# A change to a kernel

A Trainium2 kernel in Tile. Each change is traced through the code before it is run; then its result is given, and at the end why.

## The reference

~~~python
import numpy as np
import jax
import jax.numpy as jnp
def _softmax(x, axis=-1):
    return jax.nn.softmax(x, axis=axis)
def _gelu(x):
    return jax.nn.gelu(x, approximate=True)
def _silu(x):
    return jax.nn.silu(x)
def _sigmoid(x):
    return jax.nn.sigmoid(x)
def _layernorm(x, axis=-1, eps=1e-5):
    m = jnp.mean(x, axis=axis, keepdims=True)
    v = jnp.var(x, axis=axis, keepdims=True)
    return (x - m) / jnp.sqrt(v + eps)
def _scatter_add(tgt, idx, src, axis=0):
    return tgt.at[idx].add(src)
def _segment_sum(src, seg, n):
    return jax.ops.segment_sum(src, seg, n)
kernel_name = 'mk_conv_preact_d2_conv_nchw384_d61436'
def setup_inputs(seed: int = 0):
    np.random.seed(seed)
    _w = jnp.asarray
    def _rec_inputs():
        import jax
        import jax.numpy as jnp
        _gk = jax.random.key(seed)
        x = -0.0003483 + 1 * jax.random.normal(jax.random.fold_in(_gk, 1), (1, 384, 192, 192), jnp.float32)
        return x
    x = _rec_inputs()
    def _L0_conv_setup():
        import jax, jax.numpy as jnp
        import numpy as np
        from jax import lax
        DIM = 384
        HEADS = 8
        DS = 2
        def _topk_softmax(attn, kk):
            idx = lax.top_k(attn, kk)[1]
            mask = jax.nn.one_hot(idx, attn.shape[-1], dtype=attn.dtype).sum(-2)
            return jax.nn.softmax(jnp.where(mask > 0, attn, -jnp.inf), axis=-1)
        key = jax.random.key(seed)
        ks = jax.random.split(key, 6)
        d = DIM
        x = jax.random.normal(ks[0], (1, d, 192, 192), jnp.float32)
        w_qkv = jax.random.normal(ks[1], (3 * d, d), jnp.float32) * 0.02
        b_qkv = jnp.zeros((3 * d,), jnp.float32)
        w_dw = jax.random.normal(ks[2], (3 * d, 1, 3, 3), jnp.float32) * 0.1
        b_dw = jnp.zeros((3 * d,), jnp.float32)
        w_proj = jax.random.normal(ks[3], (d, d), jnp.float32) * 0.02
        b_proj = jnp.zeros((d,), jnp.float32)
        temperature = jnp.ones((HEADS, 1, 1), jnp.float32)
        a1 = jnp.array([0.2], jnp.float32)
        a2 = jnp.array([0.2], jnp.float32)
        a3 = jnp.array([0.2], jnp.float32)
        a4 = jnp.array([0.2], jnp.float32)
        return {'x': x, 'w_qkv': w_qkv, 'b_qkv': b_qkv, 'w_dw': w_dw, 'b_dw': b_dw, 'w_proj': w_proj, 'b_proj': b_proj, 'temperature': temperature, 'a1': a1, 'a2': a2, 'a3': a3, 'a4': a4}
    _L0_conv_all = _L0_conv_setup()
    _L0_conv_in = {k: v for k, v in _L0_conv_all.items() if k in ('w_qkv', 'b_qkv', 'w_dw', 'b_dw', 'w_proj', 'b_proj', 'temperature', 'a1', 'a2', 'a3', 'a4', )}
    del _L0_conv_all
    def _L1_conv_setup():
        import jax, jax.numpy as jnp
        import numpy as np
        STRIDE = 1
        PAD = 3
        def _dwconv(x, w, stride, pad):
            C = x.shape[1]
            return jax.lax.conv_general_dilated(x, w, window_strides=(stride, stride), padding=[(pad, pad), (pad, pad)], dimension_numbers=('NCHW', 'OIHW', 'NCHW'), feature_group_count=C)
        key = jax.random.key(seed)
        k1, k2 = jax.random.split(key)
        x = jax.random.normal(k1, (16, 384, 64, 64), dtype=jnp.float32)
        k_sz = 7
        fan_out = 1 * k_sz * k_sz
        std = np.sqrt(2.0 / fan_out).astype(np.float32)
        weight = jax.random.normal(k2, (384, 1, k_sz, k_sz), dtype=jnp.float32) * std
        return {'x': x, 'weight': weight}
    _L1_conv_all = _L1_conv_setup()
    _L1_conv_in = {k: v for k, v in _L1_conv_all.items() if k in ('weight', )}
    del _L1_conv_all
    return {
        "x": x,
        "L0_conv_w_qkv": _L0_conv_in["w_qkv"],
        "L0_conv_b_qkv": _L0_conv_in["b_qkv"],
        "L0_conv_w_dw": _L0_conv_in["w_dw"],
        "L0_conv_b_dw": _L0_conv_in["b_dw"],
        "L0_conv_w_proj": _L0_conv_in["w_proj"],
        "L0_conv_b_proj": _L0_conv_in["b_proj"],
        "L0_conv_temperature": _L0_conv_in["temperature"],
        "L0_conv_a1": _L0_conv_in["a1"],
        "L0_conv_a2": _L0_conv_in["a2"],
        "L0_conv_a3": _L0_conv_in["a3"],
        "L0_conv_a4": _L0_conv_in["a4"],
        "L1_conv_weight": _L1_conv_in["weight"],
    }
def reference(x, L0_conv_w_qkv, L0_conv_b_qkv, L0_conv_w_dw, L0_conv_b_dw, L0_conv_w_proj, L0_conv_b_proj, L0_conv_temperature, L0_conv_a1, L0_conv_a2, L0_conv_a3, L0_conv_a4, L1_conv_weight):
    import jax
    import jax.numpy as jnp
    def _L0_conv_ref(x, w_qkv, b_qkv, w_dw, b_dw, w_proj, b_proj, temperature, a1, a2, a3, a4):
        import jax, jax.numpy as jnp
        import numpy as np
        from jax import lax
        DIM = 384
        HEADS = 8
        DS = 2
        def _topk_softmax(attn, kk):
            idx = lax.top_k(attn, kk)[1]
            mask = jax.nn.one_hot(idx, attn.shape[-1], dtype=attn.dtype).sum(-2)
            return jax.nn.softmax(jnp.where(mask > 0, attn, -jnp.inf), axis=-1)
        b, c, h, w = x.shape
        qkv = jnp.einsum('bchw,oc->bohw', x, w_qkv) + b_qkv[None, :, None, None]
        hs, ws = (h // DS, w // DS)
        qkv = qkv.reshape(b, 3 * c, hs, DS, ws, DS).max(axis=(3, 5))
        qkv = lax.conv_general_dilated(qkv, w_dw, (1, 1), 'SAME', feature_group_count=3 * c, dimension_numbers=('NCHW', 'OIHW', 'NCHW'))
        qkv = qkv + b_dw[None, :, None, None]
        q, k, v = jnp.split(qkv, 3, axis=1)
        hw = hs * ws
        C = c // HEADS
        q = q.reshape(b, HEADS, C, hw)
        k = k.reshape(b, HEADS, C, hw)
        v = v.reshape(b, HEADS, C, hw)
        q = q / jnp.clip(jnp.linalg.norm(q, axis=-1, keepdims=True), 1e-12)
        k = k / jnp.clip(jnp.linalg.norm(k, axis=-1, keepdims=True), 1e-12)
        attn = jnp.einsum('bhcn,bhdn->bhcd', q, k) * temperature[None]
        out = _topk_softmax(attn, C // 2) @ v * a1 + _topk_softmax(attn, C * 2 // 3) @ v * a2 + _topk_softmax(attn, C * 3 // 4) @ v * a3 + _topk_softmax(attn, C * 4 // 5) @ v * a4
        out = out.reshape(b, c, hs, ws)
        out = jax.nn.gelu(out, approximate=False)
        out = jnp.repeat(jnp.repeat(out, DS, axis=2), DS, axis=3)
        out = jnp.einsum('bchw,oc->bohw', out, w_proj) + b_proj[None, :, None, None]
        return out
    def _L1_conv_ref(x, weight):
        import jax, jax.numpy as jnp
        import numpy as np
        STRIDE = 1
        PAD = 3
        def _dwconv(x, w, stride, pad):
            C = x.shape[1]
            return jax.lax.conv_general_dilated(x, w, window_strides=(stride, stride), padding=[(pad, pad), (pad, pad)], dimension_numbers=('NCHW', 'OIHW', 'NCHW'), feature_group_count=C)
        w_sym = (weight + jnp.rot90(weight, k=1, axes=(2, 3)) + jnp.rot90(weight, k=2, axes=(2, 3)) + jnp.rot90(weight, k=3, axes=(2, 3))) * 0.25
        return _dwconv(x, w_sym, STRIDE, PAD)
    def _gn(v, G=32, eps=1e-5):
        B_, C_, H_, W_ = v.shape
        g = v.reshape(B_, G, C_ // G, H_, W_)
        m = jnp.mean(g, axis=(2, 3, 4), keepdims=True)
        s = jnp.var(g, axis=(2, 3, 4), keepdims=True)
        return ((g - m) / jnp.sqrt(s + eps)).reshape(v.shape)
    def _ln_c(v, eps=1e-6):
        m = jnp.mean(v, axis=1, keepdims=True)
        s = jnp.var(v, axis=1, keepdims=True)
        return (v - m) / jnp.sqrt(s + eps)
    def _ln_t(v, eps=1e-5):
        m = jnp.mean(v, axis=-1, keepdims=True)
        s = jnp.var(v, axis=-1, keepdims=True)
        return (v - m) / jnp.sqrt(s + eps)
    def _to_tokens(v):
        B_, C_, H_, W_ = v.shape
        return v.reshape(B_, C_, H_ * W_).transpose(0, 2, 1)
    def _from_tokens(t, like):
        B_, C_, H_, W_ = like.shape
        return t.transpose(0, 2, 1).reshape(B_, C_, H_, W_)
    x = x + _L0_conv_ref(_gn(x), L0_conv_w_qkv, L0_conv_b_qkv, L0_conv_w_dw, L0_conv_b_dw, L0_conv_w_proj, L0_conv_b_proj, L0_conv_temperature, L0_conv_a1, L0_conv_a2, L0_conv_a3, L0_conv_a4)
    x = x + _L1_conv_ref(_gn(x), L1_conv_weight)
    return x
~~~

## The kernel

This version passes the check below. Parts that the changes do not touch are left out, as marked.

~~~python
from contextlib import ExitStack
import concourse.bass as bass
import concourse.tile as tile
from concourse import mybir
from concourse.masks import make_identity
from concourse._compat import with_exitstack
F32 = mybir.dt.float32
AF = mybir.ActivationFunctionType
ALU = mybir.AluOpType
AX = mybir.AxisListType
P = 128
C = 384
KT = C // P
O3 = 3 * C
CT = O3 // P
HW = 192
PS = HW // 2
HEADS = 8
HC = C // HEADS
KKS = (HC // 2, HC * 2 // 3, HC * 3 // 4, HC * 4 // 5)
GROUPS = 32
GC = C // GROUPS
PR = 4
NB = PS // PR
# ... lines 25 to 32 left out
MEET = [
    [
        dt
        for dt in range(KT)
        if any(
            (TURN + ct * P + j) % C // HC in range(dt * P // HC, ((dt + 1) * P - 1) // HC + 1)
# ... lines 39 to 49 left out
KS = 7
TR = 32
NT = HW // TR
ED = 8
# ... lines 54 to 77 stand in the diff
@with_exitstack
def conv_preact_d2(
    ctx: ExitStack,
    tc: tile.TileContext,
    x: bass.AP,
    wqkvT: bass.AP,
    bqkv: bass.AP,
    wdw: bass.AP,
    bdw: bass.AP,
    wprojT: bass.AP,
    bproj: bass.AP,
    temp: bass.AP,
    a1: bass.AP,
    a2: bass.AP,
    a3: bass.AP,
    a4: bass.AP,
    w7: bass.AP,
    out: bass.AP,
):
    nc = tc.nc
    PSUM = bass.MemoryType.PSUM
    xv = x.rearrange("(t p) n -> p t n", p=P)
    const = ctx.enter_context(tc.tile_pool(name="const", bufs=1))
# ... lines 101 to 106 stand in the diff
    nc.vector.memset(ones, 1.0)
    halfneg = const.tile([P, KT], F32, name="halfneg")
    nc.vector.memset(halfneg, -0.5)
    halfpos = const.tile([P, 2 * KT], F32, name="halfpos")
    nc.vector.memset(halfpos, 0.5)
    gsel = const.tile([P, KT, C], F32, name="gsel")
    nc.gpsimd.memset(gsel, 1.0)
    for kt in range(KT):
        g = gsel[:, kt, :].rearrange("p (g j) -> p g j", j=GC)
        nc.gpsimd.affine_select(
            out=g, in_=g, compare_op=ALU.is_ge, fill=0.0, base=kt * P,
            pattern=[[-GC, GROUPS], [0, GC]], channel_multiplier=1,
        )
        nc.gpsimd.affine_select(
            out=g, in_=g, compare_op=ALU.is_ge, fill=0.0, base=GC - 1 - kt * P,
            pattern=[[GC, GROUPS], [0, GC]], channel_multiplier=-1,
        )
    hsel = const.tile([HEADS, C], F32, name="hsel")
    nc.gpsimd.memset(hsel, 1.0)
    hv = hsel.rearrange("p (g j) -> p g j", j=HC)
    nc.gpsimd.affine_select(
        out=hv, in_=hv, compare_op=ALU.is_equal, fill=0.0, base=0,
# ... lines 129 to 151 left out
    w7s = const.tile([P, KT, KS, KS], F32, name="w7s")
# ... lines 153 to 175 left out
        for kt in range(KT):
# ... lines 177 to 192 left out
    def along_free(dst, src, pool, name, tag=None, pin=lambda ins: ins):
# ... lines 194 to 204 left out
    ROW = (NT + 2) * (PS + 2)
    def row_tiles(pool, name, n):
        t = pool.tile([P, n * KT * ROW], F32, name=name)
        rows = [
# ... lines 209 to 212 left out
    vrows, rowbuf = row_tiles(rowp, "rows", 3)
# ... lines 214 to 243 left out
    spots = [rowbuf[:, k * 512 : (k + 1) * 512] for k in range(3 * KT * ROW // 512)]
# ... lines 245 to 252 left out
    keep = tc.keep_in_program_order
    with tc.tile_pool(name="stp", bufs=1) as stp, tc.tile_pool(name="xsp", bufs=5) as xsp:
# ... lines 255 to 314 left out
        mids = stp.tile([P, KT + 1], F32, name="mids0")
# ... lines 316 to 353 left out
        for kt in range(TWO):
            normed(kt, total(f"gs0_{kt}", 2, terms[kt]), mids[:, kt : kt + 1])
        for kt in range(TWO):
# ... lines 357 to 359 left out
        for lo, hi in ((0, 2 * C), (2 * C, O3)):
            for kt in range(TWO):
                nc.scalar.mul(wq[:, kt, lo:hi], wq[:, kt, lo:hi], rstd0[:, kt : kt + 1])
        def begin(i):
            b, ct, g = begun_qk[i]
            ps = next(large)
            rows = held[b].rearrange("p t (r c) -> p t r c", c=HW)
# ... lines 367 to 380 left out
        kt = TWO
        mid = mids[:, kt : kt + 1]
# ... lines 383 to 404 left out
        stats0, settled = normed(kt, ps, mid)
# ... lines 406 to 426 left out
    with tc.issue_after(loaded):
        whole = (C - TURN) // P
# ... lines 429 to 431 left out
        over = C - TURN - whole * P
        nc.sync.dma_start(wp[0:over, whole], wprojT[C - over :])
        nc.sync.dma_start(wp[over:P, whole], wprojT[0:TURN])
    sumd = const.tile([P, CT], F32, name="sumd")
    with tc.issue_after(settled):
        nc.vector.tensor_reduce(sumd, wd, AX.X, ALU.add)
    negb = const.tile([P, CT], F32, name="negb")
    bdb = const.tile([P, CT], F32, name="bdb")
    def fill(dst, ct, *shape):
# ... lines 441 to 443 left out
        src = ones[:, 0:n]
        if len(shape) == 2:
            src = src.rearrange("p (a b) -> p a b", b=shape[1])
        nc.scalar.mul(dst, src, negb[:, ct : ct + 1])
    def row_borders(tiles):
        for ct, t in enumerate(tiles):
# ... lines 450 to 456 stand in the diff
    def image_rows(ct, b, t0, nt):
        return bass.AP(
            x.tensor,
            x.offset + (ct * P * HW + t0 * TR + b * RB) * HW,
            [[HW * HW, P], [TR * HW, nt], [1, RB * HW]],
        )
    def convolve(i, t0, ct, xb, pin):
        b, rows = order[i], place(i)
        o = (2 * KT + ct) * P
        ps = pv.tile([P, UT, 512], F32, name=f"pv{b}_{t0}_{ct}", tag="pv")
        for u in range(UT):
            for kt in range(KT):
                pin(
                    nc.tensor.matmul(
                        ps[:, u, 0 : RB * HW], wq[:, kt, o : o + P], xb[:, u, kt, :],
# ... lines 472 to 474 left out
        pin(
            nc.vector.tensor_reduce(
                rows[ct][:, 1 + t0 : 1 + t0 + UT, 1 : PS + 1],
                ps[:, :, 0 : RB * HW].rearrange("p u (a w b) -> p u w a b", a=2, b=2),
                AX.XY,
# ... lines 480 to 483 left out
    def depthwise_v(i, ct, dys, pin=lambda ins: ins):
        b = order[i % NBC]
        if (i, ct) not in vbs:
            tag = f"vlast{i}" if i >= NBC - 1 else "vb"
            vbs[i, ct] = vp.tile(
                [P, NT, PS], F32, name=f"vb{i}_{ct}", tag=tag, bufs=KT if i >= NBC - 1 else 2 * KT
            )
        dst = vbs[i, ct]
        for dy in dys:
            r = b + dy - 1
            t0 = 1 + r // NBC
            rows = place(i + dy - 1)[ct]
            for j in range(3):
                src = rows[:, t0 : t0 + NT, j : j + PS]
                w = wd[:, 2 * KT + ct, 3 * dy + j : 3 * dy + j + 1]
                if (i, ct) in begun:
                    pin(nc.vector.scalar_tensor_tensor(dst, src, w, dst, ALU.mult, ALU.add))
                else:
                    begun.add((i, ct))
                    pin(
                        nc.vector.tensor_scalar(
                            dst, src, w, bdb[:, 2 * KT + ct : 2 * KT + ct + 1], ALU.mult, ALU.add
                        )
                    )
    with ExitStack() as bx:
        padp = bx.enter_context(tc.tile_pool(name="padp", bufs=1))
        qkp = bx.enter_context(tc.tile_pool(name="qkp", bufs=5))
# ... lines 511 to 516 stand in the diff
                keep(
                    nc.gpsimd.tensor_copy(
                        bass.AP(
                            g.tensor,
                            g.offset + (GP + ED - 1) * ED,
                            [g.ap[0], [ED, KS], [GP * ED, KS], [GP * ED + 1, ED]],
                        ),
                        w7s[:, kt].unsqueeze(3).to_broadcast([P, KS, KS, ED]),
# ... lines 525 to 527 left out
                cs = slice(kt * P, (kt + 1) * P)
                for i in range(1, WIN - 1):
                    f = row_of(i)
                    for k in range(2):
                        keep(nc.gpsimd.dma_start(
                            wt[k, f : f + ED, cs].rearrange("f c n -> c f n"),
                            bass.AP(
                                g.tensor,
                                g.offset + (k * GP * ED + i - 1) * ED,
                                [g.ap[0], [GP * ED, ED], [1, ED * ED]],
                            ),
                        ))
                    if i % 2 == 0:
                        yield
# ... lines 542 to 547 stand in the diff
                            wt[b, f : f + ED, cs].rearrange("f c n -> c f n"),
                            z.rearrange("p (f n) -> p f n", f=ED),
                        )
        rings = [
# ... lines 552 to 555 left out
        def pinned(ins):
            keep(ins)
            while ins.ins.engine == mybir.EngineType.PE and between and next(between[0], between) is between:
                between.pop(0)
            return ins
        def pooled(b, ct, xb, taps):
            rows = xb.rearrange("p t (r c) -> p t r c", c=HW)
            t = ring[ct]
            r0 = 1 + b % 3 * PR
            for g in range(3):
                begun, there = sums_qk.pop((b, ct, g), (None, False))
                ps = begun
                if not there:
                    ps = next(large)
                    if begun is not None:
                        nc.scalar.copy(ps, begun)
# ... lines 572 to 601 left out
        def bordered(b, ct):
            t = ring[ct]
            row = slice(1, PS + 1)
# ... lines 605 to 610 left out
        def depthwise(b, ct, dst, pin):
            r0 = b % 3 * PR
            acc = sum_bank(b)[:, 0:C].rearrange("p (r c) -> p r c", c=PS)
            for tap in range(9):
                i, j = divmod(tap, 3)
                src = ring[ct][:, r0 + i : r0 + i + PR, j : j + PS]
# ... lines 617 to 692 left out
        def transposed(b, ct, dst):
# ... lines 694 to 700 left out
            flat = dst.rearrange("p h w -> p (h w)")
# ... lines 702 to 706 left out
            waiting.append(squared(b, ct, flat))
# ... lines 708 to 714 left out
        def unit(b, ct, tap):
# ... lines 716 to 718 left out
            dst = begun_dw[b, ct]
            flat = dst.rearrange("p h w -> p (h w)")
            r0 = b % 3 * PR
            i, j = divmod(tap, 3)
            src = ring[ct][:, r0 + i : r0 + i + PR, j : j + PS]
# ... lines 724 to 730 left out
            else:
                part = parts[turn_of_part % len(parts)]
# ... lines 733 to 749 left out
        def summed_up():
            for b in range(1, NB):
                for ct in (1, 2, 3, 5):
                    dst = begun_dw.pop((b, ct))
                    r0 = b % 3 * PR
                    acc = sum_bank(b)[:, 0:C].rearrange("p (r c) -> p r c", c=PS)
                    before = dst
                    for tap in range(AHEAD_TAPS[ct], 9):
                        i, j = divmod(tap, 3)
                        src = ring[ct][:, r0 + i : r0 + i + PR, j : j + PS]
# ... lines 760 to 791 left out
        flat = more.rearrange("p k n -> p (k n)")
# ... lines 793 to 857 left out
        for b in range(2):
            xb = held.pop(b)
            for ct in range(2 * KT):
                dst, taps = None, iter(())
                if b > 0:
                    dst = qkp.tile([P, PR, PS], F32, name=f"qk{b}_{ct}", tag="qk")
# ... lines 864 to 890 left out
        def share(n):
            b, pair, half = groups[n]
            product(bank_of(n), combos[:, pair, 0], mixes[half][:, 2], True)
            keep(nc.scalar.copy(shared5[n % 2], bank_of(n)[:, 0:HN]))
        def base(n):
            b, pair, half = groups[n]
            product(bank_of(n), wq_of(0, 2 * pair), block_of(xbs[b], 0, 0, half), True)
            keep(nc.scalar.copy((bank_b0, bank_b1)[n % 2][:, 0:HN], bank_of(n)[:, 0:HN]))
        def second(n):
            b, pair, half = groups[n]
# ... lines 901 to 918 left out
        for n, (b, pair, half) in enumerate(groups):
# ... lines 920 to 982 left out
            r0 = 1 + b % 3 * PR
            wide = added.rearrange("p k (h w e) -> p k h w e", w=PS // 2, e=2)
# ... lines 985 to 996 left out
        later = [u for s in range(3) for u in units_of(NB, s)]
# ... lines 998 to 1042 left out
    def attention(ap):
# ... lines 1044 to 1049 left out
        for i, (mt, r0, r1, h) in enumerate(PIECES):
# ... lines 1051 to 1059 left out
        after = ap.tile([P, HH], F32, name="after")
# ... lines 1061 to 1071 left out
        before, behind = [ap.tile([P, KT, HC], F32, name=n) for n in ("before", "behind")]
# ... lines 1073 to 1098 left out
        top = ap.tile([P, KT], F32, name="top")
# ... lines 1100 to 1118 left out
        for i, kk in enumerate(KKS):
# ... lines 1120 to 1125 left out
        flat = em.rearrange("p i t c -> p (i t) c")
# ... lines 1127 to 1136 left out
        for i, (mt, r0, r1, h) in enumerate(PIECES):
# ... lines 1138 to 1140 left out
        for dt in range(KT):
            lo, hi = dt * P // HC * HC, ((dt + 1) * P - 1) // HC * HC + HC
# ... lines 1143 to 1165 left out
        for kt in range(KT):
# ... lines 1167 to 1196 left out
    ysum = const.tile([P, KT, NBC, 2], F32, name="ysum")
    sqsum = const.tile([P, KT, NBC, 2], F32, name="sqsum")
    mid1 = const.tile([P, KT], F32, name="mid1")
    negmid = const.tile([P, KT], F32, name="negmid")
    gp = dx.enter_context(tc.tile_pool(name="gp", bufs=1))
    yp = dx.enter_context(tc.tile_pool(name="yp", bufs=3))
# ... lines 1203 to 1209 stand in the diff
    def attend(i, pin=lambda ins: ins):
        b = order[i % NBC]
        vb = [vbs.pop((i, ct)).rearrange("p t c -> p (t c)") for ct in range(KT)]
        gl = gp.tile([P, KT, PBC], F32, name=f"gl{b}", tag="gl")
        for h in range(2):
            for ct in range(KT):
                dts = MEET[ct]
                ps = ptr.tile([P, C], F32, name=f"po{b}_{ct}_{h}", tag="tr")
# ... lines 1218 to 1228 left out
    sdv = sd.rearrange("(r p) c n -> r c p n", p=ED)
    def dve_keep(ins):
        return keep(ins) if ins.ins.engine == mybir.EngineType.DVE else ins
# ... lines 1232 to 1253 left out
    def load_r(i, ot):
        if i == NBC - 1:
            return xvs[:, :, ot]
        xr = xp2.tile([P, NT, RB * HW], F32, name=f"xr{order[i % NBC]}_{ot}", tag="xr")
        nc.sync.dma_start(xr, image_rows(ot, order[i % NBC], 0, NT))
        return xr
    def residual(i, ot, y, xr, pin):
        b = order[i % NBC]
        flat = sxs[(i * KT + ot) % len(sxs)]
        xq = xr.rearrange("p t (a j e) -> p a t j e", a=RB, e=ED)
        for a in range(RB):
            for e in (1, 0):
# ... lines 1266 to 1272 stand in the diff
                        y,
                        ALU.add,
                    )
# ... lines 1276 to 1281 left out
            nc.vector.tensor_tensor(m, m, chmean[:, ot : ot + 1], ALU.add)
            nc.vector.tensor_scalar_mul(negmid[:, ot : ot + 1], m, -1.0)
        for a in range(RB):
# ... lines 1285 to 1291 stand in the diff
                )
            )
            if a == 0:
# ... lines 1295 to 1310 stand in the diff
    spare = [(NBC, ct, dy) for ct in range(KT) for dy in (1, 2)]
    spare += [(NBC - 1, ct, 2) for ct in range(KT)]
    spare += [()] * (NBC - AHEAD - 1 - len(spare)) + [(NBC - 1, 0, 0)]
    for i in range(AHEAD, NBC):
# ... lines 1315 to 1345 left out
    for j, dys in ((NBC - 2, (2,)), (NBC - 1, (0, 1))):
        for ct in range(KT):
            depthwise_v(j, ct, dys[1:] if (j, ct) == (NBC - 1, 0) else dys, keep)
    before = [()] * KT
    for j in range(NBC - 2, NBC + 1):
        gl = attend(j, keep)
        after = []
        for ot in range(KT):
# ... lines 1354 to 1359 left out
            if (j, ot) == (NBC - 2, 1):
                for ct in range(KT):
                    depthwise_v(NBC, ct, (0,), keep)
        before = after
# ... lines 1364 to 1367 left out
    psx.close()
    with ExitStack() as ex_:
        fixed = ex_.enter_context(tc.tile_pool(name="fixed", bufs=1))
# ... lines 1371 to 1394 stand in the diff
        def queue(n):
            engine = nc.sync if n < 2 else nc.scalar
            return lambda dst, src: keep(engine.dma_start(dst, src))
        def load_w(n):
            w = wbufs[n % len(wbufs)]
            queue(n)(
                w.rearrange("p b c n -> p b (c n)"), wt[:, :, span(n)].rearrange("b k c n -> k b (c n)")
            )
# ... lines 1403 to 1419 stand in the diff
            mains[n] = load_main(n)
        mv1 = const.tile([P, KT, 2], F32, name="mv1")
        yt = const.tile([P, KT], F32, name="yt")
        nc.vector.tensor_reduce(yt, ysum.rearrange("p t b h -> p t (b h)"), AX.X, ALU.add)
        nc.vector.scalar_tensor_tensor(
            mv1[:, :, 0], yt, 1.0 / (PS * PS), chmean, ALU.mult, ALU.add
        )
        nc.vector.tensor_reduce(mv1[:, :, 1], sqsum.rearrange("p t b h -> p t (b h)"), AX.X, ALU.add)
        nc.vector.tensor_tensor(yt, mv1[:, :, 0], mid1, ALU.subtract)
        nc.vector.tensor_tensor(yt, yt, yt, ALU.mult)
        nc.vector.scalar_tensor_tensor(
            mv1[:, :, 1], mv1[:, :, 1], 1.0 / (HW * HW), yt, ALU.mult, ALU.subtract
        )
        mean1 = const.tile([P, KT], F32, name="mean1")
        rstd1 = const.tile([P, KT], F32, name="rstd1")
        def busy(ps, n):
            for _ in range(n):
                keep(nc.tensor.matmul(ps[:, 0:H], wp[:, 0, 0:P], wp[:, 1, 0:H], start=True, stop=True))
        with tc.tile_pool(name="gps1", bufs=1, space=PSUM) as gps:
            ps = over_groups(gps, mid1.unsqueeze(2), 1, "gs_mid1")
            gmid = const.tile([P, KT], F32, name="gmid")
            nc.vector.tensor_scalar_mul(gmid, ps[:, :, 0], 1.0 / GC)
            busy(gps.tile([P, 512], F32, name="busy"), 16)
            ps = over_groups(gps, about(mv1, gmid, "1"), 2, "gs1")
            norm_of(ps, gmid, mean1, rstd1, "1")
# ... lines 1445 to 1466 stand in the diff
            keep(nc.vector.tensor_scalar_mul(dg, ident, src[:, kt : kt + 1]))
            return dg
        def along(dst, src, kt):
            ps = pc.tile([P, 2, 512], F32, name=f"al{kt}", tag="pc")
# ... lines 1471 to 1494 stand in the diff
        off1 = const.tile([P, KT], F32, name="off1")
# ... lines 1496 to 1554 stand in the diff
        def swapped(n, apart):
            res = outp.tile([P, NT, RQ, HW], F32, name=f"res{n}", tag="res")
            for k in range(NT):
                keep(
                    nc.vector.transpose(
                        res[:, k].rearrange("p r (j q) -> p j r q", q=ED)[:, :, ::-1],
# ... lines 1561 to 1573 stand in the diff
            if n + 2 < steps:
# ... lines 1575 to 1582 stand in the diff
            for q in range(CB // 2):
                ps = pc.tile([P, 2, 512], F32, name=f"pc{n}_{q}", tag="pc")
# ... lines 1585 to 1597 stand in the diff
                c = n * CB + 2 * q
                o = n % 2 * CB + 2 * q
                src = ps[:, :, 0 : 2 * NT * NJ].rearrange("p k (t n) -> p k t n", t=NT)
                dst = apart[:, :, o : o + 2].rearrange("p t k n -> p k t n")
                if q == 3:
                    keep(nc.vector.tensor_scalar_mul(dst, src, rb[:, c : c + 1]))
                else:
# ... lines 1605 to 1622 stand in the diff
                swapping = swapped(n // 2, apart)
        for _ in swapping:
            pass
# ... lines 1626 to 1675 left out
~~~

## The check

Each version is built for the chip and then run in the instruction-level simulator with its race detector on. The run must end, and the outputs must be finite and agree with the reference within bounds. A version can fail by a data race, a semaphore race, a deadlock, NaN or inf, wrong values, a read of memory that it has not written, or a refusal by the build. The simulator fills memory that was never written with NaN and refuses most reads of bytes that still belong to an earlier tile. Tile gives a tile its slot at its first write; tiles of one tag take their slots in the order in which the code first writes them, while other ready work may be reordered; a deadlock over slots is found when the kernel is built.

## Change 1, to the kernel above

~~~diff
--- before.py
+++ after.py
@@ -54,24 +54,25 @@
 NJ = HW // ED
 JP = NJ + 1
 STRIPS = NT * JP
-PLACES = {1: 0, 2: STRIPS, 3: 2 * STRIPS, 0: 3 * STRIPS, 4: 3 * STRIPS + JP}
-SLOTS = 4 * NT + 1
-FIRST_ROW, LAST_ROW = 3 * NT, 4 * NT
+PITCH = 160
+PLACES = {1: 0, 2: PITCH, 3: 2 * PITCH, 0: 3 * PITCH, 4: 3 * PITCH + JP}
+RUN = 3 * PITCH + STRIPS + JP + 1
+FIRST, LAST = PLACES[0], PLACES[0] + STRIPS
 TURNS = ((1, 2), (3, 0))
-RUN = SLOTS * JP
 HALO = KS // 2
 Q = 32
 RQ = Q // ED
 WIN = 2 * ED
 GP = 3 * ED - 3
 ONE = (WIN - 1) * ED
+ROWS = 6
 def row_of(i):
-    return (0, 2, 1, 3)[i // RQ] * Q + i % RQ * ED
+    return (1, 2, 0, 3)[i // RQ] * Q + i % RQ * ED
 RB = 2
 NBC = TR // RB
 PBC = NT * PS
 UT = 2
-FIRST = NBC - 3
+AT_FIRST = NBC - 3
 CB = 8
 CO = 16
 Z = 512
@@ -101,6 +102,7 @@
     dram = ctx.enter_context(tc.tile_pool(name="dram", bufs=1, space=bass.MemoryType.DRAM))
     sd = dram.tile([ED * ED, C, RUN], F32, name="sd")
     wt = dram.tile([2, P, C, ED * ED], F32, name="wt")
+    marks = dram.tile([ROWS, RUN], F32, name="marks")
     ident = const.tile([P, P], F32, name="ident")
     make_identity(nc, ident)
     ones = const.tile([P, P], F32, name="ones")
@@ -450,7 +452,7 @@
             fill(t[:, :, 0 : PS + 2 : PS + 1], 2 * KT + ct, NT + 2, 2)
             fill(t[:, 0, :], 2 * KT + ct, PS + 2)
             fill(t[:, NT + 1, :], 2 * KT + ct, PS + 2)
-    order = [(FIRST + i) % NBC for i in range(NBC)]
+    order = [(AT_FIRST + i) % NBC for i in range(NBC)]
     def place(i):
         i %= NBC
         return vrows[i] if i < 2 else vrows[2 + (i - 2) % 3]
@@ -511,6 +513,28 @@
         trp = bx.enter_context(tc.tile_pool(name="trp", bufs=1))
         gwp = bx.enter_context(tc.tile_pool(name="gwp", bufs=1))
         def weights():
+            top, bottom = FIRST, PLACES[3] + STRIPS - JP
+            for f0, f1 in ((0, 4), (4, ROWS)):
+                g = gwp.tile([P, WIN, GP, ED], F32, name=f"marks{f0}", tag="g")
+                line = g.rearrange("p w g e -> p (w g e)")[0:1]
+                keep(nc.gpsimd.memset(line, 0.0))
+                for f in range(f0, f1):
+                    row = line[:, (f - f0) * RUN : (f - f0 + 1) * RUN]
+                    if f == 0:
+                        spots = [row]
+                    elif f == 1:
+                        spots = [
+                            row[:, PLACES[u] + j : PLACES[u] + j + STRIPS - JP * (u > 0) + 1 : JP]
+                            for u in range(4) for j in (0, JP - 1)
+                        ]
+                    else:
+                        at = (top, bottom)[f % 2]
+                        spots = [row[:, at : at + JP : JP - 1 if f > 3 else 1]]
+                    for spot in spots:
+                        keep(nc.gpsimd.memset(spot, 1.0))
+                keep(nc.gpsimd.dma_start(
+                    marks[f0:f1], line[:, 0 : (f1 - f0) * RUN].rearrange("p (f n) -> p f n", n=RUN)
+                ))
             for kt in range(KT):
                 g = gwp.tile([P, WIN, GP, ED], F32, name=f"g{kt}", tag="g")
                 keep(nc.gpsimd.memset(g, 0.0))
@@ -542,6 +566,12 @@
         with tc.issue_after(loaded):
             for kt in range(KT):
                 cs = slice(kt * P, (kt + 1) * P)
+                for r0, at in ((0, FIRST), (RQ, LAST)):
+                    for r in range(r0, r0 + RQ, 2):
+                        nc.sync.dma_start(
+                            sd[r * ED : (r + 2) * ED, cs, at : at + JP].rearrange("f c n -> c f n"),
+                            z[:, 0 : 2 * ED * JP].rearrange("p (f n) -> p f n", n=JP),
+                        )
                 for b in range(2):
                     for f in (0, ONE):
                         nc.sync.dma_start(
@@ -1203,7 +1233,7 @@
     sxp = dx.enter_context(tc.tile_pool(name="sxp", bufs=1))
     sxs = []
     for i in range(3):
-        t = sxp.tile([P, JP + RB * ED * STRIPS + JP], F32, name=f"sx{i}")
+        t = sxp.tile([P, 1 + RB * ED * STRIPS + PITCH - STRIPS], F32, name=f"sx{i}")
         nc.gpsimd.memset(t, 0.0)
         sxs.append(t)
     junk = wq[:, 0:2, 0 : ED // 2 * NT * NJ].rearrange("p k (n j) -> p k n j", j=NJ)
@@ -1266,7 +1296,7 @@
                 pin(
                     nc.vector.tensor_tensor(
                         bass.AP(
-                            flat.tensor, flat.offset + JP + (a * ED + e) * STRIPS,
+                            flat.tensor, flat.offset + 1 + (a * ED + e) * STRIPS,
                             [flat.ap[0], [JP, NT], [1, NJ], [2 * STRIPS, ED // 2]],
                         ),
                         xq[:, a, :, :, e:ED:2],
@@ -1285,7 +1315,7 @@
             pin(
                 nc.scalar.activation(
                     junk,
-                    flat[:, JP + a * ED * STRIPS : JP + (a + 1) * ED * STRIPS].rearrange(
+                    flat[:, 1 + a * ED * STRIPS : 1 + (a + 1) * ED * STRIPS].rearrange(
                         "p (k n j) -> p k n j", k=2, j=JP
                     )[:, :, :, 0:NJ],
                     AF.Square, bias=negmid[:, ot : ot + 1], accum_out=sqsum[:, ot, b, a : a + 1],
@@ -1295,16 +1325,15 @@
                 yield
         cs = slice(ot * P, (ot + 1) * P)
         u, r = divmod(b * RB + RQ, ED)
-        lead = JP * (u == 4)
-        o = PLACES[u] - lead
-        n = STRIPS + JP * (u % 4 == 0)
+        o, n = PLACES[u], STRIPS if u % 4 == 0 else PITCH
+        engine = nc.gpsimd if i < NBC else nc.sync
         for a in range(RB):
             for e in (0, RQ):
-                nc.gpsimd.dma_start(
+                engine.dma_start(
                     sdv[r + a, cs, RQ - e : ED - e, o : o + n],
                     bass.AP(
                         flat.tensor,
-                        flat.offset + JP + (a * ED + e) * STRIPS - (e > 0) - lead,
+                        flat.offset + 1 + (a * ED + e) * STRIPS - (e > 0),
                         [flat.ap[0], [STRIPS, RQ], [1, n]],
                     ),
                 )
@@ -1371,24 +1400,67 @@
         wbufs = [fixed.tile([P, 2, CB, ED * ED], F32, name=f"w_{i}") for i in range(3)]
         wide = ex_.enter_context(tc.tile_pool(name="wide", bufs=1))
         eye = wide.tile([P, 2, ED, RQ], F32, name="eye")
-        mask = wide.tile([P, 2], F32, name="mask")
-        mb, sb, rb = [wide.tile([P, C], F32, name=name) for name in ("mb", "sb", "rb")]
-        mm = wide.tile([P, C, 2], F32, name="mm")
-        offs = wide.tile([P, KT, ED * ED], F32, name="offs")
+        mids = wide.tile([P, GROUPS, 2, ED * RQ], F32, name="mids")
+        sb, rb = [wide.tile([P, C], F32, name=name) for name in ("sb", "rb")]
+        edges = wide.tile([P, KT, 2, ROWS, ED * ED], F32, name="edges")
         datap = ex_.enter_context(tc.tile_pool(name="datap", bufs=1))
-        mainbufs = [datap.tile([P, CB, SLOTS, JP], F32, name=f"main{i}") for i in range(3)]
+        mainbufs = [datap.tile([P, CB, RUN], F32, name=f"main{i}") for i in range(3)]
         outp = ex_.enter_context(tc.tile_pool(name="outp", bufs=2))
         for k in range(2):
             for h in range(2):
                 nc.gpsimd.tensor_copy(
                     eye[:, k, h * RQ : (h + 1) * RQ],
-                    ident[:, (1 + h) * Q : (2 + h) * Q].rearrange("k (r p) -> k r p", p=ED)[
+                    ident[:, 2 * h * Q : (2 * h + 1) * Q].rearrange("k (r p) -> k r p", p=ED)[
                         :, ::-1, (1 - k) * RQ : (2 - k) * RQ
                     ],
                 )
-        for k in range(2):
-            hits = ident.rearrange("k (r p) -> k r p", p=ED)[:, :, k * RQ : (k + 1) * RQ]
-            nc.vector.tensor_reduce(mask[:, k : k + 1], hits, AX.XY, ALU.add)
+        ge = nc.gpsimd
+        few = HALO * HALO
+        table = wide.tile([P, KT, HALO + 2 * few], F32, name="table")
+        sums_of, firsts_of, lasts_of = [
+            table[:, :, a : a + n] for a, n in ((0, HALO), (HALO, few), (HALO + few, few))
+        ]
+        cumul = wide.tile([P, KT, HALO, KS], F32, name="cumul")
+        with tc.issue_after(settled):
+            ge.tensor_copy(cumul[:, :, 0], w7s[:, :, 0])
+            for k in range(1, HALO):
+                ge.tensor_tensor(cumul[:, :, k], cumul[:, :, k - 1], w7s[:, :, k], ALU.add)
+            for name, at in ((firsts_of, lambda m: m), (lasts_of, lambda m: KS - 1 - m)):
+                grid = name.rearrange("p t (k m) -> p t k m", m=HALO)
+                ge.tensor_copy(grid[:, :, :, 0], cumul[:, :, :, at(0)])
+                for m in range(1, HALO):
+                    ge.tensor_tensor(
+                        grid[:, :, :, m], grid[:, :, :, m - 1], cumul[:, :, :, at(m)], ALU.add
+                    )
+            ge.tensor_copy(sums_of, cumul[:, :, :, 0])
+            for m in range(1, KS):
+                ge.tensor_tensor(sums_of, sums_of, cumul[:, :, :, m], ALU.add)
+            ge.memset(edges, 0.0)
+        grid = edges.rearrange("p t b f (r q) -> p t b f r q", q=ED)
+        low, high = slice(0, HALO), slice(ED - HALO, ED)
+        def place_edge(dst, src):
+            for kt in range(KT):
+                ge.tensor_copy(dst[:, kt], src[:, kt])
+        def lined(b, f, r, q, dim, back):
+            src = sums_of[:, :, ::-1] if back else sums_of
+            place_edge(grid[:, :, b, f, r, q], src.unsqueeze(dim).to_broadcast(
+                [P, KT, HALO, ED] if dim == 3 else [P, KT, ED, HALO]
+            ))
+        every = slice(0, ED)
+        lined(0, 1, every, low, 2, True)
+        lined(1, 1, every, high, 2, False)
+        lined(0, 2, high, every, 3, False)
+        lined(0, 3, low, every, 3, True)
+        corner = {}
+        for name, t in (("f", firsts_of), ("l", lasts_of)):
+            corner[name] = t.rearrange("p t (k m) -> p t k m", m=HALO)
+        place_edge(grid[:, :, 0, 4, high, low], corner["f"][:, :, :, ::-1])
+        place_edge(grid[:, :, 1, 4, high, high], corner["l"])
+        place_edge(grid[:, :, 0, 5, low, low], corner["l"][:, :, ::-1, ::-1])
+        place_edge(grid[:, :, 1, 5, low, high], corner["f"][:, :, ::-1])
+        for b in range(2):
+            for f in (4, 5):
+                ge.tensor_scalar_mul(edges[:, :, b, f], edges[:, :, b, f], -1.0)
         steps = C // CB
         def span(n):
             return slice(n * CB, (n + 1) * CB)
@@ -1403,17 +1475,12 @@
             return w
         def load_main(n):
             main = mainbufs[n % len(mainbufs)]
-            for k in range(2):
-                queue(n)(
-                    main[2 * k * Q : (2 * k + 1) * Q].rearrange("p c t j -> p c (t j)"),
-                    sd[k * Q : (k + 1) * Q, span(n)],
-                )
+            queue(n)(main[Q : 3 * Q], sd[:, span(n)])
             return main
         ws, mains = {0: load_w(0)}, {}
         for main in mainbufs:
             nc.sync.dma_start(
-                main[ONE : ONE + 1].rearrange("p c t j -> p (c t j)"),
-                ones[0 : CB * 5, 0 : RUN // 5],
+                main[ONE : ONE + ROWS], marks.unsqueeze(1).to_broadcast([ROWS, CB, RUN])
             )
         for n in range(2):
             ws[n] = ws[n] if n == 0 else load_w(n)
@@ -1445,22 +1512,35 @@
         std1 = const.tile([P, KT], F32, name="std1")
         def tiled(kt):
             return slice(kt * P, (kt + 1) * P)
-        def middle(n):
+        half = (ED + 1) * RQ
+        def middle(n, add):
+            centre = ws[n].rearrange("p b c n -> p b (c n)")
             for i in range(0, CB, 4):
-                c = n * CB + i
-                for k in range(2):
-                    mid = ws[n][0 : 3 * Q, k, i : i + 4].rearrange(
-                        "p c (r q) -> p (c r) q", q=ED
-                    )[:, :, k * RQ : (k + 1) * RQ]
-                    keep(
-                        nc.vector.scalar_tensor_tensor(
-                            mid,
-                            eye[0 : 3 * Q, k].rearrange("p r q -> p (r q)").unsqueeze(1).to_broadcast(
-                                [3 * Q, 4, ED * RQ]
-                            ),
-                            sb[0 : 3 * Q, c : c + 1], mid, ALU.mult, ALU.add,
-                        )
-                    )
+                g = (n * CB + i) // GC
+                mid = bass.AP(
+                    ws[n].tensor, ws[n].offset + i * ED * ED,
+                    [[ws[n].ap[0][0], 3 * Q], [CB * ED * ED + RQ, 2], [ED, 4 * ED], [1, RQ]],
+                )
+                keep(
+                    add(
+                        mid, mid,
+                        mids[0 : 3 * Q, g].unsqueeze(2).to_broadcast([3 * Q, 2, 4, ED * RQ]),
+                        ALU.add,
+                    )
+                )
+        def middles(kt):
+            lo, hi = [-(-k * P // GC) for k in (kt, kt + 1)]
+            n = hi - lo
+            keep(
+                nc.vector.tensor_tensor(
+                    mids[:, lo:hi].rearrange("p g b n -> p g (b n)"),
+                    eye.rearrange("p b r q -> p (b r q)").unsqueeze(1).to_broadcast(
+                        [P, n, 2 * ED * RQ]
+                    ),
+                    sb[:, lo * GC : hi * GC : GC].unsqueeze(2).to_broadcast([P, n, 2 * ED * RQ]),
+                    ALU.mult,
+                )
+            )
         pc = ex_.enter_context(tc.tile_pool(name="pc", bufs=4, space=PSUM))
         def diagonal(src, kt):
             dg = wide.tile([P, P], F32, name=f"al_dg{kt}", tag="al_dg", bufs=3)
@@ -1471,24 +1551,13 @@
             dg = diagonal(src, kt)
             keep(nc.tensor.matmul(ps[:, 0, 0:P], ones, dg, start=True, stop=True))
             return lambda: keep(nc.vector.tensor_copy(dst[:, tiled(kt)], ps[:, 0, 0:P]))
-        def masked(kt):
-            keep(
-                nc.vector.tensor_tensor(
-                    mm[:, tiled(kt), :],
-                    mb[:, tiled(kt)].unsqueeze(2).to_broadcast([P, P, 2]),
-                    mask.unsqueeze(1).to_broadcast([P, P, 2]),
-                    ALU.mult,
-                )
-            )
         idle = pc.tile([P, 2, 512], F32, name="idle", tag="pc")
         busy(idle[:, 0], 2)
-        along(mb, mean1, 0)()
-        busy(idle[:, 0], 2)
-        masked(0)
         nc.vector.reciprocal(std1, rstd1)
         along(sb, std1, 0)()
-        busy(idle[:, 0], 3)
-        middle(0)
+        busy(idle[:, 0], 5)
+        middles(0)
+        middle(0, nc.vector.tensor_tensor)
         sumw = const.tile([P, KT], F32, name="sumw")
         with tc.issue_after(settled):
             nc.vector.tensor_reduce(sumw, w7s.rearrange("p t a b -> p t (a b)"), AX.X, ALU.add)
@@ -1496,59 +1565,60 @@
         nc.vector.tensor_tensor(sumw, sumw, mean1, ALU.mult)
         nc.vector.tensor_tensor(off1, mean0, std1, ALU.mult)
         nc.vector.tensor_tensor(off1, off1, sumw, ALU.subtract)
-        nc.vector.tensor_scalar_mul(offs[:, 0, :], ones[:, 0 : ED * ED], off1[:, 0:1])
+        def edged(kt):
+            keep(
+                nc.vector.tensor_scalar_mul(
+                    edges[:, kt].rearrange("p b f n -> p (b f n)"),
+                    edges[:, kt].rearrange("p b f n -> p (b f n)"), mean1[:, kt : kt + 1],
+                )
+            )
+            keep(
+                nc.vector.tensor_scalar_mul(
+                    edges[:, kt, 0, 0], ones[:, 0 : ED * ED], off1[:, kt : kt + 1]
+                )
+            )
+            for b in range(2):
+                keep(
+                    (nc.sync, nc.scalar)[b].dma_start(
+                        wt[b, ONE : ONE + ROWS, tiled(kt)].rearrange("f c n -> c f n"),
+                        edges[:, kt, b],
+                    )
+                )
+        edged(0)
         for n in ws:
             nc.sync.dma_start(
-                ws[n][ONE : ONE + 1, 0], offs[span(n), 0, :]
+                ws[n][ONE : ONE + ROWS].rearrange("p b c n -> p b (c n)"),
+                wt[:, ONE : ONE + ROWS, span(n)].rearrange("b k c n -> k b (c n)"),
             )
         along(rb, rstd1, 0)()
         for kt in range(1, KT):
-            nc.vector.tensor_scalar_mul(offs[:, kt, :], ones[:, 0 : ED * ED], off1[:, kt : kt + 1])
-        nc.sync.dma_start(wt[0, ONE].rearrange("(t p) n -> p t n", p=P), offs)
-        def borders(n, engines):
-            main, cs = mains[n], span(n)
-            for engine, base, slot in zip(engines, (0, 2 * Q), (FIRST_ROW, LAST_ROW)):
-                ends = main[base : base + Q, :, :, 0 : JP : JP - 1]
-                keep(
-                    engine.tensor_tensor(
-                        ends, ends,
-                        mm[base : base + Q, cs].unsqueeze(2).to_broadcast([Q, CB, SLOTS, 2]),
-                        ALU.add,
-                    )
-                )
-                keep(
-                    engine.tensor_copy(
-                        main[base : base + Q, :, slot],
-                        mb[base : base + Q, cs].unsqueeze(2).to_broadcast([Q, CB, JP]),
-                    )
-                )
+            edged(kt)
         def below(n, copy, base, rows, cs=slice(0, CB)):
             main = mains[n]
-            to = main[base + Q : base + Q + rows, cs].rearrange("p c t j -> p c (t j)")
-            src = main[base : base + rows, cs].rearrange("p c t j -> p c (t j)")
-            keep(copy(to[:, :, 0 : 2 * STRIPS], src[:, :, STRIPS : 3 * STRIPS]))
-            dims = list(src.ap)
+            to, src = main[base[0] : base[0] + rows, cs], main[base[1] : base[1] + rows, cs]
+            keep(copy(to[:, :, 0 : 2 * PITCH], src[:, :, PITCH : 3 * PITCH]))
+            turns = to[:, :, 2 * PITCH : 4 * PITCH].rearrange("p c (k n) -> p c k n", k=2)
             keep(
                 copy(
-                    to[:, :, 2 * STRIPS : 4 * STRIPS].rearrange("p c (k n) -> p c k n", k=2),
+                    turns[:, :, :, 0:STRIPS],
                     bass.AP(
                         src.tensor, src.offset + PLACES[4],
-                        [dims[0], dims[1], [-PLACES[4], 2], [1, STRIPS]],
+                        [src.ap[0], src.ap[1], [-PLACES[4], 2], [1, STRIPS]],
                     ),
                 )
             )
-        def stored(n, res, k):
-            for quad in range(P // Q):
+        def stored(n, res, part):
+            for quad in part:
                 h, g = divmod(quad, 2)
-                for kk in range(3 * k, 3 * k + 3):
-                    row = TURNS[h][k] * ED + (1 - g) * RQ + 2 * (kk % 3) * TR
+                for k in range(2):
+                    row = TURNS[h][k] * ED + (1 - g) * RQ
                     keep(
                         nc.sync.dma_start(
                             bass.AP(
                                 out.tensor, out.offset + (n * CO * HW + row) * HW,
-                                [[HW * HW, CO], [TR * HW, 2], [1, RQ * HW]],
+                                [[HW * HW, CO], [TR * HW, NT], [1, RQ * HW]],
                             ),
-                            res[quad * Q : (quad + 1) * Q, kk].rearrange("p r n -> p (r n)"),
+                            res[quad * Q + k : (quad + 1) * Q : 2].rearrange("p t r n -> p t (r n)"),
                         )
                     )
         columns = 2 * NJ
@@ -1561,13 +1631,12 @@
                         apart[:, k].rearrange("p c (s j) -> p j (c s)", j=NJ),
                     )
                 )
-                if k % 3 == 2:
-                    stored(n, res, k // 3)
                 yield
-        borders(0, (nc.gpsimd, nc.vector))
+            stored(n, res, (0, 2, 1, 3))
+        LOWER = ((0, Q), Q), ((3 * Q, 2 * Q), KS * ED - Q)
         for cs in (slice(0, 2), slice(2, CB)):
-            below(0, nc.gpsimd.tensor_copy, 0, Q, cs)
-            below(0, nc.scalar.copy, 2 * Q, KS * ED - Q, cs)
+            below(0, nc.gpsimd.tensor_copy, *LOWER[0], cs)
+            below(0, nc.scalar.copy, *LOWER[1], cs)
         swapping = iter(())
         later = {2 * kt: kt for kt in range(1, KT)}
         for n in range(steps):
@@ -1575,8 +1644,8 @@
                 ws[n + 2] = load_w(n + 2)
                 mains[n + 2] = load_main(n + 2)
             if n + 1 < steps:
-                borders(n + 1, (nc.gpsimd, nc.gpsimd))
-                below(n + 1, nc.gpsimd.tensor_copy, 0, Q)
+                middle(n + 1, nc.gpsimd.tensor_tensor)
+                below(n + 1, nc.gpsimd.tensor_copy, *LOWER[0])
             w, main = ws.pop(n), mains.pop(n)
             if n % 2 == 0:
                 apart = outp.tile([P, NT, CO, columns], F32, name=f"apart{n}", tag="apart")
@@ -1585,13 +1654,15 @@
                 for k in range(2):
                     i = 2 * q + k
                     for j in range(2):
-                        rows = ONE + 1 - j
                         for h in range(2):
                             keep(
                                 nc.tensor.matmul(
                                     ps[h * 2 * Q : (h + 1) * 2 * Q, k, 0 : 2 * NT * NJ],
-                                    w[0:rows, j, i],
-                                    main[0:rows, i, 2 * NT * h : 2 * NT * (h + 1), j : j + NJ],
+                                    w[0 : ONE + ROWS, j, i],
+                                    bass.AP(
+                                        main.tensor, main.offset + i * RUN + 2 * h * PITCH + j,
+                                        [[main.ap[0][0], ONE + ROWS], [JP, NT], [PITCH, 2], [1, NJ]],
+                                    ),
                                     start=(j == 0), stop=(j == 1), skip_group_check=True,
                                 )
                             )
@@ -1605,18 +1676,17 @@
                     keep(nc.scalar.mul(dst, src, rb[:, c : c + 1]))
                 next(swapping, None)
                 if q == 0 and n + 1 < steps:
-                    middle(n + 1)
-                    below(n + 1, nc.scalar.copy, 2 * Q, KS * ED - Q)
+                    below(n + 1, nc.scalar.copy, *LOWER[1])
                 if q == 1 and n in later:
-                    dgs = [diagonal(v, later[n]) for v in (mean1, std1, rstd1)]
+                    dgs = [diagonal(v, later[n]) for v in (std1, rstd1)]
             if n in later:
                 ps = pc.tile([P, 2, 512], F32, name=f"al{later[n]}", tag="pc")
                 for i, dg in enumerate(dgs):
                     cs = slice(i * P, (i + 1) * P)
                     keep(nc.tensor.matmul(ps[:, 0, cs], ones, dg, start=True, stop=True))
-                for i, d in enumerate((mb, sb, rb)):
+                for i, d in enumerate((sb, rb)):
                     keep(nc.vector.tensor_copy(d[:, tiled(later[n])], ps[:, 0, i * P : (i + 1) * P]))
-                masked(later[n])
+                middles(later[n])
             if n % 2:
                 for _ in swapping:
                     pass
~~~

### Trace

1. The diff, in order.
 - Constants: `PITCH = 160`, new `PLACES`, `RUN`, `FIRST`, `LAST`, `ROWS = 6`. `row_of` goes from `(0, 2, 1, 3)` to `(1, 2, 0, 3)`. The old `FIRST` becomes `AT_FIRST`.
 - A new DRAM tile `marks`, filled through tag `g` of `gwp`.
 - New zero DMAs into `sd` at `FIRST` and `LAST`. The zero DMAs into `wt` keep `for f in (0, ONE)`.
 - `sx` tiles, residual writes and the `sd` stores: lead 1, length `PITCH`.
 - Final phase: `mids`, `edges`, `table`, `cumul` replace `mb`, `mm`, `mask`, `offs`. `mainbufs` become flat. `eye` takes other columns of `ident`.
 - `load_main` fills `main[Q : 3 * Q]`, and `marks` fill partitions 120 to 125.
 - `middle`, `middles`, `edged`, `below`, `stored` and the matmul operands are rewritten.

2. Constants. ED = 8, NJ = 24, JP = 25, NT = 6, STRIPS = 150. PLACES is 1:0, 2:160, 3:320, 0:480, 4:505. RUN = 480 + 150 + 25 + 1 = 656, FIRST = 480, LAST = 630, ONE = 15 * 8 = 120. `AT_FIRST` appears in `order`, so the old use of `FIRST` is renamed there.

3. `marks`. The scratch line holds 16 * 21 * 8 = 2688 floats and the larger group needs 4 * 656 = 2624. The memset clears the line first and the ones follow through `keep` on the same tile. Groups 0..3 and 4..5 cover all six rows. The last spot for u = 0 starts at 480 and its top index is 480 + 24 + 150 = 654, inside 656. This closes.

4. `sx` bounds. The size is 1 + 2400 + 10 = 2411. The furthest read has a = 1, e = 4: start 1 + 12 * 150 - 1 = 1800, plus 3 * 150 + 160 = 610, ending at 2410. It fits. The tail is cleared by `nc.gpsimd.memset(t, 0.0)`.

5. Coverage of `sd` columns. Are all 656 written? u = 1, 2, 3 write [0,160), [160,320), [320,480). For rows r = 4..7, u = 0 writes [480,630) and the zero DMA at `LAST` writes [630,655). For r = 0..3, the zero DMA at `FIRST` writes [480,505) and u = 4 writes [505,655). Column 655 has no writer in the printed lines, yet `queue(n)(main[Q : 3 * Q], sd[:, span(n)])` carries it into SBUF. The matmul's highest column is 320 + 160 + 1 + 125 + 23 = 629, and `below` reads to 654 at most. The column is therefore transported but never computed on. It remains a read of unwritten DRAM.

6. Window layout. Data rows 32..63 are sd r = 0..3 and rows 64..95 are r = 4..7. `LOWER[0]` copies 32..63 of the next place to 0..31. `LOWER[1]` copies 24 partitions from 64 to 96..119. So window row i = 0..3 stands at 32, 4..7 at 64, 8..11 at 0 and 12..15 at 96, which is what `row_of` says. `eye` taking columns 0..31 and 64..95 agrees, since the centre rows are i = 8..11 and 4..7.

7. Who writes each 8-row strip of `wt`? The weight loop is `for i in range(1, WIN - 1)`, i = 1..14, with `f = row_of(i)`.
 - i = 1, 2, 3 give f = 40, 48, 56.
 - i = 4..7 give f = 64, 72, 80, 88.
 - i = 8..11 give f = 0, 8, 16, 24.
 - i = 12, 13, 14 give f = 96, 104, 112.
 
 The strip at 32..39 belongs to i = 0, which the loop skips.

8. Does another write supply 32..39? The zero writes are `for f in (0, ONE):` with `wt[b, f : f + ED, cs]`, covering 0..7 and 120..127. Under the old `row_of`, `row_of(0)` was 0 and the literal matched. Now `row_of(0)` is 32 and the literal has not followed. `edged` writes only `wt[b, ONE : ONE + ROWS, ...]`, 120..125. No printed line writes `wt[:, 32:40]`. The old strips were complete with exactly these writers, so nothing printed suggests a hidden one.

9. Who reads 32..39? `load_w` takes `wt[:, :, span(n)]`, all 128 rows, into `ws[n]`. The later reload covers only `ONE : ONE + ROWS`. `middle` then reads and adds over `3 * Q` = 96 partitions, including 32..39. The matmul takes `w[0 : ONE + ROWS, j, i]`, again including them. The unwritten bytes are NaN, and the data opposite them cannot cancel NaN in the contraction. Every output column would be hit from n = 0 onward.

10. A second consequence: strip 0..7 now has two writers, the weights of i = 8 from gpsimd and the zeros from sync. Both touch one DRAM tile, so their dependency is tracked. If the zeros are last, the taps of i = 8 are lost; if the weights are last, they survive. This is a value fault at most, behind step 9.

11. `middle` operands. The view is 96 x 2 x 32 x 4 with pair stride 8 * 64 + 4 = 516, and the addend is 96 x 2 x 4 x 32. Both hold 256 elements per partition in order c, r, q. Each group of 4 channels lies in one group of 12. For kt = 0, `middles` fills groups 0..10 and reads `sb` at 0, 12, ..., 120, all in the first tile. For kt = 1, lo = 11 reads channel 132. This closes.

12. `below` and the matmul. `turns` splits columns 320..639. k = 0 takes source 505..654 and k = 1 takes 0..149: place 3 is followed by 4, and place 0 by 1. The gap columns stay unread by the matmul. Output size is 6 * 2 * 24 = 288 floats, below 512, and each k has its own 512-float bank. Engine accesses start at partitions 0, 32, 64 or 96. GpSimd touches only SBUF in `middle` and `below`, as the Trainium skill's PSUM page requires.

13. `stored` and `swapped`. `res[quad * Q + k : (quad + 1) * Q : 2]` gives 16 partitions for CO = 16, written as NT blocks of 4 rows. The DMA comes after all six transposes of `res`. This closes.

14. Weighing. Certain on every schedule: `wt` rows 32..39 are never written and are loaded by `load_w(0)`, then used by `middle(0, ...)` and the first matmul. Column 655 of `sd` is a lesser unwritten read. The clash on rows 0..7 comes after. The expected failure is a read of never-written memory; the same cause could instead be reported as NaN on the way.

Verdict before the run: it reads memory that it has not written, or goes out of bounds (chance of passing: 4 in 100).

### Result

The version produced NaN or inf.

~~~text
NonfiniteError: wt_61 has 8192 nan elements, 6.25%
~~~

## Trying a fix

Steps 7 to 9 hold: the 8192 NaN in `wt_61` are 8 rows times 2 * 8 * 64, 6.25% of `load_w`'s 131072, rows 32 to 39. The zero DMA must follow `row_of(0)`. Step 5's column 655 needs a writer or removal; nothing uses it, so `RUN` drops it.

~~~diff
--- before.py
+++ after.py
@@ -57,5 +57,5 @@
 PITCH = 160
 PLACES = {1: 0, 2: PITCH, 3: 2 * PITCH, 0: 3 * PITCH, 4: 3 * PITCH + JP}
-RUN = 3 * PITCH + STRIPS + JP + 1
+RUN = 3 * PITCH + STRIPS + JP
 FIRST, LAST = PLACES[0], PLACES[0] + STRIPS
 TURNS = ((1, 2), (3, 0))
@@ -574,5 +574,5 @@
                         )
                 for b in range(2):
-                    for f in (0, ONE):
+                    for f in (row_of(0), ONE):
                         nc.sync.dma_start(
                             wt[b, f : f + ED, cs].rearrange("f c n -> c f n"),
~~~

The zeros now fill rows 32 to 39 and 120 to 127 while the weights fill the other fourteen strips, so all 128 rows of `wt` are written and rows 0 to 7 have one writer. With `RUN` at 655 the stores and zero DMAs cover every column of `sd`; the last slice ends at 655 and `below` reads to 654. The remaining risk is a value fault in the new edge weights, or a left-out line that counts on 656. Chance of passing: 85 in 100.

The patched version passed the check.

The run confirms that the NaN is gone and that all outputs agree with the reference; the patched version was not run on a chip. The patch cures the fault, adds no ordering and gives up nothing of the change but one padding column of `sd`, `marks` and the main buffers. No run tested the `RUN` hunk alone, so whether column 655 would have stopped the check is not proven.

## Why change 1 failed

The rule that decides the case is that a scratch tensor loaded whole needs a writer for each of its strips. The weight loop skips two strips, the one at `row_of(0)` and the one at `ONE`, and the zero DMAs have to write both. Before the change `row_of` began with 0, so the literal in `for f in (0, ONE)` named that strip and protected it; the new table moved the strip and left the literal behind.

The same rule covers the columns of `sd`: each column that a load takes needs a writer. `load_main` takes whole rows, and 655 columns have one.

A chip would be harmed: by the code, the matmul contracts `w[0 : ONE + ROWS, j, i]`, so leftover bytes in 32..39 multiply real data. Column 655 is never computed on, so that gap concerns the checker only.

The trace in hindsight. The trace named the right cause but the wrong kind: step 14 said "The expected failure is a read of never-written memory" and kept NaN only as the alternative, while the check reported NaN. Steps 7 and 8 decided it. Step 6 is false in "12..15 at 96": `LOWER[1]` copies KS * ED - Q = 24 partitions, 96..119, which are i = 12..14, and 120 onward holds the marks.

Two slips change nothing: step 3's last spot for u = 0 starts at 504, not 480 (its top index 654 is right), and step 1's "length `PITCH`" does not hold for the `sd` stores of u = 0 and 4, which have length `STRIPS`, as step 5 counts them. The result settles step 8's doubt about a hidden writer. Step 5's column 655 is gone from the patched version, and so is step 10's clash on rows 0..7. In step 10 the weights of i = 8 come last: the zero DMAs stand right behind the definition of the generator `weights()` and are traced before it is first advanced.

To carry over. When a layout function such as `row_of` is permuted, look for literals that stood for one of its values, and recount that every strip of the DRAM scratch still has a writer. With a new row length, check the last column too.
